# A change to a kernel

A Trainium2 kernel in raw Bass. Each change is traced through the code before it is run; then its result is given, and at the end why.

## The inputs

From the reference program:

~~~python
kernel_name = 'mk_adj_preln_d1_adj_r2_907318'
_drawn_inputs = setup_inputs
def setup_inputs(seed: int=0):
    np.random.seed(seed)
    _w = jnp.asarray
    def _rec_inputs():
        import jax
        import jax.numpy as jnp
        _gk = jax.random.key(seed)
        x = -0.0002928 + 1 * jax.random.normal(jax.random.fold_in(_gk, 1), (8192, 256), jnp.float32)
        _w = (1.0 + jnp.arange(8192, dtype=jnp.float32)) ** (-0.5)
        _w = _w / _w.mean()
        _pij = jnp.clip(0.000244141 * _w[:, None] * _w[None, :], 0.0, 1.0)
        _a = jax.random.uniform(jax.random.fold_in(_gk, 2), (8192, 8192)) < _pij
        adj = _a.astype(jnp.int32)
        return (x, adj)
    x, adj = _rec_inputs()
    def _L0_gnn_setup():
        import jax, jax.numpy as jnp
        import numpy as np
        N, D_IN, D_OUT = (4096, 256, 256)
        key = jax.random.key(seed)
        ks = jax.random.split(key, 8)
        scale_in = 1.0 / np.sqrt(D_IN)
        scale_cat = 1.0 / np.sqrt(2 * D_OUT)
        return {'x': jax.random.normal(ks[0], (N, D_IN), dtype=jnp.float32), 'adj': jax.random.randint(ks[1], (N, N), 0, 2, dtype=jnp.int32), 'W_self': jax.random.uniform(ks[2], (D_IN, D_OUT), jnp.float32, -scale_in, scale_in), 'b_self': jax.random.uniform(ks[3], (D_OUT,), jnp.float32, -scale_in, scale_in), 'W_nb': jax.random.uniform(ks[4], (D_IN, D_OUT), jnp.float32, -scale_in, scale_in), 'b_nb': jax.random.uniform(ks[5], (D_OUT,), jnp.float32, -scale_in, scale_in), 'W_comb': jax.random.uniform(ks[6], (2 * D_OUT, D_OUT), jnp.float32, -scale_cat, scale_cat), 'b_comb': jax.random.uniform(ks[7], (D_OUT,), jnp.float32, -scale_cat, scale_cat)}
    _L0_gnn_all = _L0_gnn_setup()
    _L0_gnn_in = {k: v for k, v in _L0_gnn_all.items() if k in ('W_self', 'b_self', 'W_nb', 'b_nb', 'W_comb', 'b_comb')}
    del _L0_gnn_all
    return {'x': x, 'adj': adj, 'L0_gnn_W_self': _L0_gnn_in['W_self'], 'L0_gnn_b_self': _L0_gnn_in['b_self'], 'L0_gnn_W_nb': _L0_gnn_in['W_nb'], 'L0_gnn_b_nb': _L0_gnn_in['b_nb'], 'L0_gnn_W_comb': _L0_gnn_in['W_comb'], 'L0_gnn_b_comb': _L0_gnn_in['b_comb']}
def setup_inputs(seed=0):
    import zlib
    import numpy as np
    out = dict(_drawn_inputs(seed))
    spreads = {}
    factors = {'L0_gnn_b_self': 5.996, 'L0_gnn_b_nb': 5.291, 'L0_gnn_b_comb': 3.152}
    for name, (base, spread) in spreads.items():
        noise = np.random.default_rng([zlib.crc32(name.encode()), seed]).standard_normal(out[name].shape)
        drawn = base * np.exp(spread * noise) if base else spread * noise
        out[name] = jnp.asarray(drawn.astype(out[name].dtype))
    for name, factor in factors.items():
        out[name] = (out[name] * factor).astype(out[name].dtype)
    return out
~~~

## The kernel

This version passes the check below.

~~~python
from contextlib import ExitStack
import concourse.bass as bass
from concourse import mybir
F32 = mybir.dt.float32
F16 = mybir.dt.float16
FP8 = mybir.dt.float8e4
I32 = mybir.dt.int32
U32 = mybir.dt.uint32
U8 = mybir.dt.uint8
ALU = mybir.AluOpType
ACT = mybir.ActivationFunctionType
P = 128
QUAD = 4
LANE = P // QUAD
SUB = 4
CHUNKS = 16
TILES = CHUNKS * SUB
PAIRS = TILES // 2
DONE = 16
ONE_BYTE = 32
EDGE = 2.0 ** -3
H_SCALE = 2.0 ** 11
W_SCALE = 2.0 ** 8
SELF_SCALE = 1.0 / (H_SCALE * W_SCALE)
Z_HELD = 2.0 ** 6
Z_SCALE = Z_HELD * SELF_SCALE
SUM_HELD = Z_HELD * EDGE
EPS = 1e-5
STAGES = 4
MASKS = 4
SLOTS = 4
XRING = 4
RING = 3
MASK_STEPS = (5, 11, 17, 23)
COUNT_STEPS = (PAIRS - 2, PAIRS - 1, PAIRS, PAIRS)
def graph_layer(nc, x, adj, w_self_t, w_nb_t, w_comb, b_cols_in, b_comb, out):
    D = w_comb.shape[1]
    HALVES = D // P
    SPAN = adj.shape[-1]
    assert D == 2 * P and SPAN * QUAD == TILES * P and adj.shape[0] == TILES * QUAD
    last = TILES - 1
    with ExitStack() as ctx:
        def sb(name, shape, dt):
            return ctx.enter_context(nc.sbuf_tensor(name, shape, dt))
        def sem(name):
            return ctx.enter_context(nc.semaphore(name))
        z16 = sb("z16", [P, TILES, 2 * D], F16)
        self_f = sb("self_f", [P, TILES, D], F32)
        stage = sb("stage", [P, STAGES, SPAN], I32)
        mask = sb("mask", [P, MASKS, SPAN], U8)
        mask_t = sb("mask_t", [P, SLOTS, CHUNKS, QUAD, LANE], U32)
        x_again = sb("x_again", [P, XRING, D], F32)
        part = sb("part", [P, D], F32)
        c_row = sb("c_row", [P, D], F32)
        fold = sb("fold", [P, LANE], F32)
        spread = sb("spread", [P, SLOTS, QUAD, LANE], F16)
        eight = sb("eight", [P, 2], F16)
        deg_part = sb("deg_part", [P, SLOTS, QUAD], F32)
        deg = sb("deg", [P, SLOTS], F32)
        rdeg = sb("rdeg", [P, SLOTS], F32)
        idle = x_again[:, XRING // 2:, :].rearrange("p i d -> p (i d)")
        ident = idle[:, 0:P]
        few = idle[:, P:2 * D]
        spare = mask_t[:, SLOTS - 2:, :, :, :].rearrange("p n c a l -> p (n c a l)").bitcast(F16)
        PAIR = 2 * 2 * HALVES * P
        h_t = spare[:, 0:RING * PAIR].rearrange("p (n i t h m) -> p n i t h m", n=RING, i=2, t=2, h=HALVES)
        w12 = spare[:, RING * PAIR:RING * PAIR + 4 * HALVES * D].rearrange("p (i h n) -> p i h n", i=2, h=HALVES)
        late = z16[:, 3 * TILES // 4:, :].rearrange("p t n -> p (t n)").bitcast(F32)
        cursor = [0]
        def early(n):
            cursor[0] += n
            assert cursor[0] <= TILES // 4 * D
            return late[:, cursor[0] - n:cursor[0]]
        ws_t = early(HALVES * D).rearrange("p (m k) -> p m k", m=HALVES)
        wn_t = early(HALVES * D).rearrange("p (m k) -> p m k", m=HALVES)
        wc = early(2 * HALVES * D).rearrange("p (h n) -> p h n", h=2 * HALVES)
        b_wide = early(2 * HALVES * P).rearrange("p (h m) -> p h m", h=2 * HALVES)
        bc_row = early(D)
        ones = early(P)
        b_cols = early(2 * HALVES)
        taken = [0]
        def small(n):
            taken[0] += n
            assert taken[0] <= 2 * D - P
            return few[:, taken[0] - n:taken[0]]
        stats = small(2 * SUB * 6).rearrange("p (e s k) -> p e s k", e=2, s=SUB)
        mean_var = small(CHUNKS * SUB * 2).rearrange("p (e s k) -> p e s k", e=CHUNKS, s=SUB)
        rstd = small(CHUNKS * SUB).rearrange("p (e s) -> p e s", e=CHUNKS)
        shift = small(CHUNKS * SUB).rearrange("p (e s) -> p e s", e=CHUNKS)
        var_s = small(2 * SUB).rearrange("p (e s) -> p e s", e=2)
        minus_mean = small(2 * SUB).rearrange("p (e s) -> p e s", e=2)
        power = small(SUB)
        turn_ps = [ctx.enter_context(nc.psum_tensor(f"turn_ps{n}", [P, 2 * D], F32)) for n in range(2)]
        pair_ps = [ctx.enter_context(nc.psum_tensor(f"pair_ps{n}", [P, 2, 2 * D], F32)) for n in range(RING)]
        acc = [pair_ps[2][:, 0, :], pair_ps[2][:, 1, :], pair_ps[0][:, 0, :], pair_ps[0][:, 1, :]]
        deg_ps = [turn_ps[0][:, 0:1], turn_ps[1][:, 0:1], pair_ps[1][:, 0, 0:1], pair_ps[1][:, 1, 0:1]]
        w_loaded = [sem(f"w_loaded{n}") for n in range(2)]
        b_loaded = sem("b_loaded")
        x_full = [sem(f"x_full{e}") for e in range(CHUNKS)]
        stage_full = [sem(f"stage_full{n}") for n in range(STAGES)]
        x_again_full = [sem(f"x_again_full{n}") for n in range(XRING)]
        zeroed = sem("zeroed")
        ident_ready = sem("ident_ready")
        fold_ready = sem("fold_ready")
        wide_ready = sem("wide_ready")
        w_product = sem("w_product")
        c_product = sem("c_product")
        w_high = sem("w_high")
        w_ready = sem("w_ready")
        c_ready = sem("c_ready")
        stats_done = sem("stats_done")
        aggr_done = sem("aggr_done")
        var_ready = sem("var_ready")
        rstd_ready = sem("rstd_ready")
        negated = sem("negated")
        shift_ready = sem("shift_ready")
        normed = sem("normed")
        h_turned = sem("h_turned")
        h_high = sem("h_high")
        h_low = sem("h_low")
        projected = sem("projected")
        z_high = sem("z_high")
        z_low = sem("z_low")
        self_copied = sem("self_copied")
        biased = sem("biased")
        masked = sem("masked")
        transposed = sem("transposed")
        counted = sem("counted")
        spread_ready = sem("spread_ready")
        deg_summed = sem("deg_summed")
        deg_clamped = sem("deg_clamped")
        rdeg_ready = sem("rdeg_ready")
        main_done = sem("main_done")
        low_added = sem("low_added")
        sum_read = sem("sum_read")
        out_ready = sem("out_ready")
        stored = sem("stored")
        block = ctx.enter_context(nc.Block())
        def chunk_of(t, e):
            return t[:, SUB * e:SUB * (e + 1), :]
        @block.sync
        def _(sp):
            def load_x(e):
                sp.dma_start(chunk_of(self_f, e).rearrange("p s d -> p (s d)"), x[e, :, :]).then_inc(x_full[e], DONE)
            def load_group(r, a):
                sp.dma_start(stage[:, a, :], adj[r * QUAD + a, :, :]).then_inc(stage_full[a], DONE)
            def load_tile(r):
                for a in range(QUAD):
                    sp.wait_ge(masked, r * QUAD + (a - STAGES + 1))
                    load_group(r, a)
            def store(r):
                sp.wait_ge(out_ready, r + 1)
                sp.dma_start(out[r, :, :], x_again[:, r % XRING, :]).then_inc(stored, DONE)
            load_x(0)
            for n, (dst, w) in enumerate(((ws_t, w_self_t), (wn_t, w_nb_t))):
                sp.dma_start(dst, w.rearrange("(h p) n -> p h n", p=P)).then_inc(w_loaded[n], DONE)
                half = slice(n * HALVES, (n + 1) * HALVES)
                sp.dma_start(wc[:, half, :], w_comb[n * D:(n + 1) * D, :].rearrange("(h p) n -> p h n", p=P)
                             ).then_inc(w_loaded[n], DONE)
            load_x(1)
            sp.dma_start(b_cols, b_cols_in[:, :]).then_inc(b_loaded, DONE)
            sp.dma_start(bc_row, b_comb.rearrange("(a n) -> a n", a=1).partition_broadcast(P)).then_inc(b_loaded, DONE)
            for e in range(2, 6):
                load_x(e)
            for a in range(QUAD):
                load_group(0, a)
                load_x(6 + a)
            for e in range(6 + QUAD, CHUNKS):
                load_x(e)
            for r in range(1, 3):
                load_tile(r)
            def x_tile(r):
                at = r % XRING
                sp.dma_start(x_again[:, at, :], x[r // SUB, :, (r % SUB) * D:(r % SUB + 1) * D]
                             ).then_inc(x_again_full[at], DONE)
            for r in range(3, 8):
                load_tile(r)
                if r - 3 >= XRING:
                    sp.wait_ge(stored, (r - 6) * DONE)
                x_tile(r - 3)
                if r >= 6:
                    store(r - 6)
            with sp.Fori(2, CHUNKS) as k:
                for n in range(SUB):
                    r = k * SUB + n
                    load_tile(r)
                    at, to = (n - 3) % SUB, (n - 6) % SUB
                    sp.wait_ge(stored, (r - 6) * DONE)
                    sp.dma_start(x_again[:, at, :], x[k - (1 if n < 3 else 0), :, at * D:(at + 1) * D]
                                 ).then_inc(x_again_full[at], DONE)
                    sp.wait_ge(out_ready, r - 5)
                    sp.dma_start(out[r - 6, :, :], x_again[:, to, :]).then_inc(stored, DONE)
            for r in range(TILES, TILES + 3):
                sp.wait_ge(stored, (r - 6) * DONE)
                x_tile(r - 3)
                store(r - 6)
            for r in range(TILES - 3, TILES):
                store(r)
            sp.wait_ge(stored, TILES * DONE)
        @block.gpsimd
        def _(pool):
            pool.memset(ident, 0.0).then_inc(zeroed, 1)
            pool.memset(power, -0.5).then_inc(zeroed, 1)
            pool.memset(ones, 1.0).then_inc(zeroed, 1)
            pool.memset(eight[:, :], SUM_HELD).then_inc(zeroed, 1)
            pool.wait_ge(zeroed, 4)
            pool.affine_select(out=ident, in_=ident, compare_op=ALU.not_equal, fill=1.0, base=0,
                               pattern=[[-1, P]], channel_multiplier=1).then_inc(ident_ready, 1)
            for e in range(CHUNKS):
                pool.wait_ge(aggr_done, SUB * (e + 1))
                pool.tensor_scalar(var_s[:, e % 2, :], mean_var[:, e, :, 1], EPS, H_SCALE ** -2,
                                   ALU.add, ALU.mult).then_inc(var_ready, 1)
                pool.tensor_scalar(minus_mean[:, e % 2, :], mean_var[:, e, :, 0], -1.0, None, ALU.mult).then_inc(negated, 1)
                pool.wait_ge(var_ready, e + 1)
                pool.tensor_tensor(rstd[:, e, :], var_s[:, e % 2, :], power, ALU.pow).then_inc(rstd_ready, 1)
                pool.wait_ge(rstd_ready, e + 1)
                pool.wait_ge(negated, e + 1)
                pool.tensor_tensor(shift[:, e, :], minus_mean[:, e % 2, :], rstd[:, e, :], ALU.mult).then_inc(shift_ready, 1)
        @block.scalar
        def _(act):
            def norm(j):
                e, s0 = divmod(2 * j, SUB)
                act.wait_ge(shift_ready, e + 1)
                for s in (s0, s0 + 1):
                    t = self_f[:, SUB * e + s, :]
                    act.activation(t, t, ACT.Relu, bias=shift[:, e, s:s + 1], scale=rstd[:, e, s:s + 1]
                                   ).then_inc(normed, 1)
            def high_of_h(j):
                act.wait_ge(h_turned, j + 1)
                if j >= RING:
                    act.wait_ge(projected, j - RING + 1)
                act.activation(h_t[:, j % RING, 0, :, :, :].rearrange("p t h m -> p (t h m)"), turn_ps[j % 2][:, :],
                               ACT.Copy).then_inc(h_high, 1)
            def high_of_z(j):
                act.activation(z16[:, 2 * j:2 * j + 2, 0:D], pair_ps[j % RING][:, :, D:2 * D], ACT.Copy, scale=Z_SCALE
                               ).then_inc(z_high, 1)
            def copy_self(j):
                act.wait_ge(projected, j + 1)
                act.activation(self_f[:, 2 * j:2 * j + 2, :], pair_ps[j % RING][:, :, 0:D], ACT.Copy, scale=SELF_SCALE
                               ).then_inc(self_copied, 1)
            def count(r, n, a):
                act.wait_ge(transposed, r * QUAD + (a + 1))
                act.activation(mask[:, a, :], mask[:, a, :], ACT.Copy,
                               accum_out=deg_part[:, n, a:a + 1]).then_inc(counted, 1)
            norm(0)
            norm(1)
            for n in range(2):
                act.wait_ge(w_product, n + 1)
                act.activation(w12[:, 0, :, n * D:(n + 1) * D],
                               pair_ps[1][:, n, :].rearrange("p (h d) -> p h d", h=HALVES), ACT.Copy, scale=W_SCALE
                               ).then_inc(w_high, 1)
            high_of_h(0)
            norm(2)
            for j in range(PAIRS + 1):
                if j + 1 < PAIRS:
                    high_of_h(j + 1)
                if j + 3 < PAIRS:
                    norm(j + 3)
                if j >= 1:
                    copy_self(j - 1)
                    high_of_z(j - 1)
                for a, at in enumerate(COUNT_STEPS):
                    if at == j:
                        count(0, 0, a)
            for r in range(1, SUB):
                for a in range(QUAD):
                    count(r, r, a)
            with act.Fori(1, CHUNKS) as k:
                for n in range(SUB):
                    r = k * SUB + n
                    act.wait_ge(spread_ready, r - 3)
                    for a in range(QUAD):
                        count(r, n, a)
        @block.tensor
        def _(pe):
            def turn(j):
                pe.wait_ge(normed, 2 * (j + 1))
                if j >= 2:
                    pe.wait_ge(h_low, j - 1)
                for t in range(2):
                    for half in range(HALVES):
                        at = (t * HALVES + half) * P
                        mm = pe.transpose(turn_ps[j % 2][:, at:at + P], self_f[:, 2 * j + t, half * P:(half + 1) * P],
                                          ident)
                mm.then_inc(h_turned, 1)
            TERMS = ((0, 0), (0, 1), (1, 0))
            def project(j):
                pe.wait_ge(h_low, j + 1)
                if j == 0:
                    pe.wait_ge(w_ready, 2)
                if j >= RING:
                    pe.wait_ge(z_low, j - RING + 1)
                    pe.wait_ge(self_copied, j - RING + 1)
                if j == 2:
                    pe.wait_ge(c_ready, 1)
                for t in range(2):
                    steps = [(half, i, w) for half in range(HALVES) for i, w in TERMS]
                    for at, (half, i, w) in enumerate(steps):
                        mm = pe.matmul(pair_ps[j % RING][:, t, :], h_t[:, j % RING, i, t, half, :], w12[:, w, half, :],
                                       start=(at == 0), stop=(at == len(steps) - 1))
                mm.then_inc(projected, 1)
            def sum_chunk(n, e):
                words = mask_t[:, n, e, :, :].rearrange("p a l -> p (a l)").bitcast(FP8)
                bytes_of = words.rearrange("p (i s) -> p i s", s=SUB)
                for s in range(SUB):
                    mm = pe.matmul(acc[n], bytes_of[:, :, s], z16[:, SUB * e + s, :],
                                   start=(e == 0 and s == 0), stop=(e == CHUNKS - 1 and s == SUB - 1))
                return mm
            def sum_degrees(r, n):
                pe.wait_ge(spread_ready, r + 1)
                pe.matmul(deg_ps[n], spread[:, n, :, :].rearrange("p a l -> p (a l)"), eight[:, 0:1],
                          start=True, stop=True).then_inc(deg_summed, 1)
            pe.wait_ge(ident_ready, 1)
            for n, w_t in enumerate((ws_t, wn_t)):
                pe.wait_ge(w_loaded[n], 2 * DONE)
                for kk in range(HALVES):
                    for m in range(HALVES):
                        mm = pe.matmul(pair_ps[1][:, n, kk * D:(kk + 1) * D], w_t[:, m, kk * P:(kk + 1) * P],
                                       wc[:, n * HALVES + m, :], start=(m == 0), stop=(m == HALVES - 1))
                mm.then_inc(w_product, 1)
            turn(0)
            turn(1)
            pe.wait_ge(wide_ready, 2 * HALVES)
            for m in range(2 * HALVES):
                mm = pe.matmul(pair_ps[2][:, 0, 0:D], b_wide[:, m, :], wc[:, m, :],
                               start=(m == 0), stop=(m == 2 * HALVES - 1))
            mm.then_inc(c_product, 1)
            for j in range(PAIRS):
                if j + 2 < PAIRS:
                    turn(j + 2)
                project(j)
            def tile(r, n, counts=()):
                pe.wait_ge(transposed, (r + 1) * QUAD)
                if not isinstance(r, int) or r >= SUB:
                    pe.wait_ge(sum_read, r - 3)
                    sum_degrees(r - 1, (n - 1) % SUB)
                if isinstance(r, int) and r == 0:
                    pe.wait_ge(z_low, PAIRS - 2)
                    pe.wait_ge(self_copied, PAIRS - 2)
                for e in range(CHUNKS):
                    if isinstance(r, int) and r == 0 and e == CHUNKS - 1:
                        pe.wait_ge(z_low, PAIRS)
                        pe.wait_ge(self_copied, PAIRS)
                    if e == CHUNKS - 4:
                        for d in counts:
                            sum_degrees(d, d % SUB)
                    mm = sum_chunk(n, e)
                mm.then_inc(main_done, 1)
            tile(0, 0)
            tile(1, 1)
            tile(2, 2, (0,))
            tile(3, 3, (1, 2))
            with pe.Fori(1, CHUNKS - 1) as k:
                for n in range(SUB):
                    tile(k * SUB + n, n)
            for n in range(SUB):
                tile(last - SUB + 1 + n, n, (last,) if n == SUB - 1 else ())
        @block.vector
        def _(dve):
            def form_mask(r, a, first=False):
                dve.wait_ge(stage_full[a], (r + 1) * DONE)
                if not first:
                    dve.wait_ge(counted, r * QUAD + (a - MASKS + 1))
                dve.tensor_scalar(mask[:, a, :], stage[:, a, :], 0.0, float(ONE_BYTE),
                                  ALU.is_gt, ALU.mult).then_inc(masked, 1)
            def turn_mask(r, n, a):
                dve.wait_ge(masked, r * QUAD + (a + 1))
                src = mask[:, a, :].bitcast(U32).rearrange("p (c l) -> p c l", l=LANE)
                dve.transpose(mask_t[:, n, :, a, :], src).then_inc(transposed, 1)
            def stats_of(p):
                e, s0 = divmod(2 * p, SUB)
                if s0 == 0:
                    dve.wait_ge(x_full[e], DONE)
                    if e >= 2:
                        dve.wait_ge(aggr_done, SUB * (e - 1))
                for s in (s0, s0 + 1):
                    dve.bn_stats(stats[:, e % 2, s, :], self_f[:, SUB * e + s, :]).then_inc(stats_done, 1)
                dve.wait_ge(stats_done, 2 * (p + 1))
                for s in (s0, s0 + 1):
                    dve.bn_aggr(mean_var[:, e, s, :], stats[:, e % 2, s, :]).then_inc(aggr_done, 1)
            def low_of_h(j):
                flat = "p t h m -> p (t h m)"
                dve.wait_ge(h_high, j + 1)
                dve.scalar_tensor_tensor(h_t[:, j % RING, 1, :, :, :].rearrange(flat), turn_ps[j % 2][:, :], 1.0,
                                         h_t[:, j % RING, 0, :, :, :].rearrange(flat), ALU.mult, ALU.subtract
                                         ).then_inc(h_low, 1)
            def low_of_z(j):
                dve.wait_ge(z_high, j + 1)
                dve.scalar_tensor_tensor(z16[:, 2 * j:2 * j + 2, D:2 * D], pair_ps[j % RING][:, :, D:2 * D], Z_SCALE,
                                         z16[:, 2 * j:2 * j + 2, 0:D], ALU.mult, ALU.subtract).then_inc(z_low, 1)
            def spread_counts(r, n):
                dve.wait_ge(counted, (r + 1) * QUAD)
                if not isinstance(r, int) or r >= SLOTS:
                    dve.wait_ge(deg_summed, r - (SLOTS - 1))
                dve.scalar_tensor_tensor(
                    spread[:, n, :, :], deg_part[:, n, :].rearrange("p (a o) -> p a o", o=1).to_broadcast([P, QUAD, LANE]),
                    1.0 / ONE_BYTE, fold[:, :].rearrange("p (o l) -> p o l", o=1).to_broadcast([P, QUAD, LANE]),
                    ALU.mult, ALU.mult).then_inc(spread_ready, 1)
            def own_of(r):
                return self_f[:, bass.ds(r, 1), :].rearrange("p o d -> p (o d)")
            def add_bias(r):
                dve.tensor_tensor(own_of(r), own_of(r), c_row[:, :], ALU.add).then_inc(biased, 1)
            def finish(r, n):
                dve.wait_ge(deg_summed, r + 1)
                dve.tensor_scalar(deg[:, n:n + 1], deg_ps[n], SUM_HELD, None, ALU.max).then_inc(deg_clamped, 1)
                dve.wait_ge(deg_clamped, r + 1)
                dve.reciprocal(rdeg[:, n:n + 1], deg[:, n:n + 1]).then_inc(rdeg_ready, 1)
                dve.wait_ge(main_done, r + 1)
                dve.wait_ge(rdeg_ready, r + 1)
                own = own_of(r)
                dve.wait_ge(biased, r + 1)
                dve.scalar_tensor_tensor(part[:, :], acc[n][:, D:2 * D], rdeg[:, n:n + 1], own, ALU.mult, ALU.add
                                         ).then_inc(low_added, 1)
                dve.wait_ge(low_added, r + 1)
                dve.scalar_tensor_tensor(part[:, :], acc[n][:, 0:D], rdeg[:, n:n + 1], part[:, :], ALU.mult, ALU.add
                                         ).then_inc(sum_read, 1)
                dve.wait_ge(sum_read, r + 1)
                dve.scalar_tensor_tensor(x_again[:, n, :], part[:, :], 0.0, x_again[:, n, :], ALU.max, ALU.add
                                         ).then_inc(out_ready, 1)
            def w_low(n):
                dve.wait_ge(w_high, n + 1)
                dve.scalar_tensor_tensor(w12[:, 1, :, n * D:(n + 1) * D],
                                         pair_ps[1][:, n, :].rearrange("p (h d) -> p h d", h=HALVES), W_SCALE,
                                         w12[:, 0, :, n * D:(n + 1) * D], ALU.mult, ALU.subtract).then_inc(w_ready, 1)
            for p in range(4):
                stats_of(p)
            dve.wait_ge(ident_ready, 1)
            for q in range(QUAD):
                rows = slice(LANE * q, LANE * (q + 1))
                dve.tensor_copy(fold[rows, :], ident[rows, rows]).then_inc(fold_ready, 1)
            dve.wait_ge(b_loaded, 2 * DONE)
            for m in range(2 * HALVES):
                dve.tensor_copy(b_wide[:, m, :], b_cols[:, m:m + 1].to_broadcast([P, P])).then_inc(wide_ready, 1)
            w_low(0)
            w_low(1)
            low_of_h(0)
            for p in range(4, 6):
                stats_of(p)
            dve.wait_ge(c_product, 1)
            dve.tensor_tensor(c_row[:, :], pair_ps[2][:, 0, 0:D], bc_row, ALU.add).then_inc(c_ready, 1)
            for j in range(PAIRS + 2):
                if j + 1 < PAIRS:
                    low_of_h(j + 1)
                if j >= 2:
                    low_of_z(j - 2)
                if j + 6 < PAIRS:
                    stats_of(j + 6)
                if j in MASK_STEPS:
                    a = MASK_STEPS.index(j)
                    form_mask(0, a, first=True)
                    turn_mask(0, 0, a)
            dve.wait_ge(self_copied, PAIRS)
            dve.wait_ge(fold_ready, QUAD)
            dve.wait_ge(c_ready, 1)
            def row_tile(r, n, chunk):
                full = not isinstance(r, int) or r >= SUB
                form_mask(r, 0)
                if full:
                    dve.wait_ge(main_done, r - 3)
                turn_mask(r, n, 0)
                form_mask(r, 1)
                if full:
                    spread_counts(r - 1, (n - 1) % SUB)
                turn_mask(r, n, 1)
                form_mask(r, 2)
                turn_mask(r, n, 2)
                if full:
                    dve.wait_ge(x_again_full[n], chunk * DONE)
                    finish(r - SUB, n)
                form_mask(r, 3)
                turn_mask(r, n, 3)
                add_bias(r)
            for r in range(1, SUB):
                row_tile(r, r, 0)
                spread_counts(r - 1, r - 1)
            add_bias(0)
            for n in range(SUB):
                row_tile(SUB + n, n, 1)
            with dve.Fori(2, CHUNKS) as k:
                for n in range(SUB):
                    row_tile(k * SUB + n, n, k)
            spread_counts(last, last % SUB)
            for n in range(SUB):
                dve.wait_ge(x_again_full[n], CHUNKS * DONE)
                finish(TILES - SUB + n, n)
_INS = ["x", "adj", "L0_gnn_W_self", "L0_gnn_W_nb", "L0_gnn_W_comb", "biases", "L0_gnn_b_comb"]
def kernel(**inputs):
    import numpy as np
    import concourse.bacc as bacc
    from concourse.bass_utils import run_bass_kernel_spmd
    nc = bacc.Bacc("TRN2", target_bir_lowering=False, num_devices=1)
    arrays, args = {}, []
    for name in _INS:
        if name == "biases":
            a = np.concatenate([inputs["L0_gnn_b_self"], inputs["L0_gnn_b_nb"]]).reshape(-1, P).transpose(1, 0)
        else:
            a = inputs[name]
        if name in ("L0_gnn_W_self", "L0_gnn_W_nb"):
            a = a.transpose(1, 0)
        if name == "adj":
            a = a.reshape(QUAD, CHUNKS, LANE, SUB, QUAD, -1).transpose(1, 3, 0, 4, 2, 5)
            a = a.reshape(TILES * QUAD, P, -1)
        if name == "x":
            a = a.reshape(QUAD, CHUNKS, LANE, -1).transpose(1, 0, 2, 3).reshape(CHUNKS, P, -1)
        a = np.ascontiguousarray(a)
        arrays[f"in_{name}_dram"] = a
        args.append(nc.dram_tensor(f"in_{name}_dram", a.shape, mybir.dt.from_np(a.dtype), kind="ExternalInput").ap())
    out = nc.dram_tensor("out_0_dram", (TILES, P, inputs["x"].shape[1]), F32, kind="ExternalOutput").ap()
    graph_layer(nc, *args, out)
    r = run_bass_kernel_spmd(nc, [arrays], core_ids=[0])
    out = r.results[0]["out_0_dram"].reshape(CHUNKS, SUB, QUAD, LANE, -1).transpose(2, 0, 3, 1, 4)
    return out.reshape(inputs["x"].shape)
~~~

## The check

Each version is built for the chip and then run in the instruction-level simulator with its race detector on. The run must end, and the outputs must be finite and agree with the reference within bounds. A version can fail by a data race, a semaphore race, a deadlock, NaN or inf, wrong values, a read of memory that it has not written, or a refusal by the build. The simulator fills memory that was never written with NaN and refuses most reads of bytes that still belong to an earlier tile.

## Change 1, to the kernel above

~~~diff
--- before.py
+++ after.py
@@ -31,6 +31,9 @@
 SLOTS = 4
 XRING = 4
 RING = 3
+PLACES = 4
+HALVED = 3
+LOAD_STEPS = (1, 7, 13, 19)
 MASK_STEPS = (5, 11, 17, 23)
 COUNT_STEPS = (PAIRS - 2, PAIRS - 1, PAIRS, PAIRS)
 def graph_layer(nc, x, adj, w_self_t, w_nb_t, w_comb, b_cols_in, b_comb, out):
@@ -63,8 +66,11 @@
         few = idle[:, P:2 * D]
         spare = mask_t[:, SLOTS - 2:, :, :, :].rearrange("p n c a l -> p (n c a l)").bitcast(F16)
         PAIR = 2 * 2 * HALVES * P
-        h_t = spare[:, 0:RING * PAIR].rearrange("p (n i t h m) -> p n i t h m", n=RING, i=2, t=2, h=HALVES)
-        w12 = spare[:, RING * PAIR:RING * PAIR + 4 * HALVES * D].rearrange("p (i h n) -> p i h n", i=2, h=HALVES)
+        W_AT = PLACES * PAIR
+        H_AT = W_AT + 4 * HALVES * D
+        h_t = spare[:, 0:W_AT].rearrange("p (n t i h m) -> p n t i h m", n=PLACES, t=2, i=2, h=HALVES)
+        w12 = spare[:, W_AT:H_AT].rearrange("p (i h n) -> p i h n", i=2, h=HALVES)
+        h16 = spare[:, H_AT:H_AT + HALVED * 2 * D].rearrange("p (n i d) -> p n i d", n=HALVED, i=2)
         late = z16[:, 3 * TILES // 4:, :].rearrange("p t n -> p (t n)").bitcast(F32)
         cursor = [0]
         def early(n):
@@ -118,6 +124,9 @@
         h_turned = sem("h_turned")
         h_high = sem("h_high")
         h_low = sem("h_low")
+        h_cast = sem("h_cast")
+        h_rest = sem("h_rest")
+        h_moved = [sem(f"h_moved{n}") for n in range(PLACES)]
         projected = sem("projected")
         z_high = sem("z_high")
         z_low = sem("z_low")
@@ -151,6 +160,15 @@
             def store(r):
                 sp.wait_ge(out_ready, r + 1)
                 sp.dma_start(out[r, :, :], x_again[:, r % XRING, :]).then_inc(stored, DONE)
+            def move(j):
+                at = j % PLACES
+                sp.wait_ge(h_rest, j + 1)
+                if j >= PLACES:
+                    sp.wait_ge(projected, j - PLACES + 1)
+                    sp.wait_ge(h_moved[at], (j // PLACES) * DONE)
+                sp.dma_start_transpose(h_t[:, at, 1, :, :, :].rearrange("p i h m -> p (i h) m"),
+                                       h16[:, j % HALVED, :, :].rearrange("p i d -> p (i d)")
+                                       ).then_inc(h_moved[at], DONE)
             load_x(0)
             for n, (dst, w) in enumerate(((ws_t, w_self_t), (wn_t, w_nb_t))):
                 sp.dma_start(dst, w.rearrange("(h p) n -> p h n", p=P)).then_inc(w_loaded[n], DONE)
@@ -160,13 +178,15 @@
             load_x(1)
             sp.dma_start(b_cols, b_cols_in[:, :]).then_inc(b_loaded, DONE)
             sp.dma_start(bc_row, b_comb.rearrange("(a n) -> a n", a=1).partition_broadcast(P)).then_inc(b_loaded, DONE)
-            for e in range(2, 6):
+            for e in range(2, 5):
                 load_x(e)
-            for a in range(QUAD):
-                load_group(0, a)
-                load_x(6 + a)
-            for e in range(6 + QUAD, CHUNKS):
-                load_x(e)
+            for j in range(PAIRS):
+                e = j // 2 + 5
+                if j % 2 == 0 and e < CHUNKS:
+                    load_x(e)
+                if j in LOAD_STEPS:
+                    load_group(0, LOAD_STEPS.index(j))
+                move(j)
             for r in range(1, 3):
                 load_tile(r)
             def x_tile(r):
@@ -206,7 +226,7 @@
             pool.wait_ge(zeroed, 4)
             pool.affine_select(out=ident, in_=ident, compare_op=ALU.not_equal, fill=1.0, base=0,
                                pattern=[[-1, P]], channel_multiplier=1).then_inc(ident_ready, 1)
-            for e in range(CHUNKS):
+            def rstd_of(e):
                 pool.wait_ge(aggr_done, SUB * (e + 1))
                 pool.tensor_scalar(var_s[:, e % 2, :], mean_var[:, e, :, 1], EPS, H_SCALE ** -2,
                                    ALU.add, ALU.mult).then_inc(var_ready, 1)
@@ -216,6 +236,20 @@
                 pool.wait_ge(rstd_ready, e + 1)
                 pool.wait_ge(negated, e + 1)
                 pool.tensor_tensor(shift[:, e, :], minus_mean[:, e % 2, :], rstd[:, e, :], ALU.mult).then_inc(shift_ready, 1)
+            def cast(j):
+                pool.wait_ge(normed, 2 * (j + 1))
+                if j >= HALVED:
+                    before = j - HALVED
+                    pool.wait_ge(h_moved[before % PLACES], (before // PLACES + 1) * DONE)
+                pool.tensor_copy(h16[:, j % HALVED, 0, :], self_f[:, 2 * j + 1, :]).then_inc(h_cast, 1)
+            rstd_of(0)
+            rstd_of(1)
+            for j in range(PAIRS):
+                cast(j)
+                if j == 0:
+                    rstd_of(2)
+                if j >= 4 and j % 2 == 0 and j // 2 + 1 < CHUNKS:
+                    rstd_of(j // 2 + 1)
         @block.scalar
         def _(act):
             def norm(j):
@@ -227,9 +261,9 @@
                                    ).then_inc(normed, 1)
             def high_of_h(j):
                 act.wait_ge(h_turned, j + 1)
-                if j >= RING:
-                    act.wait_ge(projected, j - RING + 1)
-                act.activation(h_t[:, j % RING, 0, :, :, :].rearrange("p t h m -> p (t h m)"), turn_ps[j % 2][:, :],
+                if j >= PLACES:
+                    act.wait_ge(projected, j - PLACES + 1)
+                act.activation(h_t[:, j % PLACES, 0, 0, :, :].rearrange("p h m -> p (h m)"), turn_ps[j % 2][:, 0:D],
                                ACT.Copy).then_inc(h_high, 1)
             def high_of_z(j):
                 act.activation(z16[:, 2 * j:2 * j + 2, 0:D], pair_ps[j % RING][:, :, D:2 * D], ACT.Copy, scale=Z_SCALE
@@ -251,11 +285,12 @@
                                ).then_inc(w_high, 1)
             high_of_h(0)
             norm(2)
+            norm(3)
             for j in range(PAIRS + 1):
                 if j + 1 < PAIRS:
                     high_of_h(j + 1)
-                if j + 3 < PAIRS:
-                    norm(j + 3)
+                if j + 4 < PAIRS:
+                    norm(j + 4)
                 if j >= 1:
                     copy_self(j - 1)
                     high_of_z(j - 1)
@@ -277,15 +312,14 @@
                 pe.wait_ge(normed, 2 * (j + 1))
                 if j >= 2:
                     pe.wait_ge(h_low, j - 1)
-                for t in range(2):
-                    for half in range(HALVES):
-                        at = (t * HALVES + half) * P
-                        mm = pe.transpose(turn_ps[j % 2][:, at:at + P], self_f[:, 2 * j + t, half * P:(half + 1) * P],
-                                          ident)
+                for half in range(HALVES):
+                    mm = pe.transpose(turn_ps[j % 2][:, half * P:(half + 1) * P],
+                                      self_f[:, 2 * j, half * P:(half + 1) * P], ident)
                 mm.then_inc(h_turned, 1)
             TERMS = ((0, 0), (0, 1), (1, 0))
             def project(j):
                 pe.wait_ge(h_low, j + 1)
+                pe.wait_ge(h_moved[j % PLACES], (j // PLACES + 1) * DONE)
                 if j == 0:
                     pe.wait_ge(w_ready, 2)
                 if j >= RING:
@@ -296,7 +330,7 @@
                 for t in range(2):
                     steps = [(half, i, w) for half in range(HALVES) for i, w in TERMS]
                     for at, (half, i, w) in enumerate(steps):
-                        mm = pe.matmul(pair_ps[j % RING][:, t, :], h_t[:, j % RING, i, t, half, :], w12[:, w, half, :],
+                        mm = pe.matmul(pair_ps[j % RING][:, t, :], h_t[:, j % PLACES, t, i, half, :], w12[:, w, half, :],
                                        start=(at == 0), stop=(at == len(steps) - 1))
                 mm.then_inc(projected, 1)
             def sum_chunk(n, e):
@@ -379,11 +413,15 @@
                 for s in (s0, s0 + 1):
                     dve.bn_aggr(mean_var[:, e, s, :], stats[:, e % 2, s, :]).then_inc(aggr_done, 1)
             def low_of_h(j):
-                flat = "p t h m -> p (t h m)"
+                flat = "p h m -> p (h m)"
                 dve.wait_ge(h_high, j + 1)
-                dve.scalar_tensor_tensor(h_t[:, j % RING, 1, :, :, :].rearrange(flat), turn_ps[j % 2][:, :], 1.0,
-                                         h_t[:, j % RING, 0, :, :, :].rearrange(flat), ALU.mult, ALU.subtract
+                dve.scalar_tensor_tensor(h_t[:, j % PLACES, 0, 1, :, :].rearrange(flat), turn_ps[j % 2][:, 0:D], 1.0,
+                                         h_t[:, j % PLACES, 0, 0, :, :].rearrange(flat), ALU.mult, ALU.subtract
                                          ).then_inc(h_low, 1)
+            def rest_of_h(j):
+                dve.wait_ge(h_cast, j + 1)
+                dve.scalar_tensor_tensor(h16[:, j % HALVED, 1, :], self_f[:, 2 * j + 1, :], 1.0,
+                                         h16[:, j % HALVED, 0, :], ALU.mult, ALU.subtract).then_inc(h_rest, 1)
             def low_of_z(j):
                 dve.wait_ge(z_high, j + 1)
                 dve.scalar_tensor_tensor(z16[:, 2 * j:2 * j + 2, D:2 * D], pair_ps[j % RING][:, :, D:2 * D], Z_SCALE,
@@ -432,15 +470,20 @@
             for m in range(2 * HALVES):
                 dve.tensor_copy(b_wide[:, m, :], b_cols[:, m:m + 1].to_broadcast([P, P])).then_inc(wide_ready, 1)
             w_low(0)
+            rest_of_h(0)
             w_low(1)
             low_of_h(0)
             for p in range(4, 6):
                 stats_of(p)
+            rest_of_h(1)
+            rest_of_h(2)
             dve.wait_ge(c_product, 1)
             dve.tensor_tensor(c_row[:, :], pair_ps[2][:, 0, 0:D], bc_row, ALU.add).then_inc(c_ready, 1)
             for j in range(PAIRS + 2):
                 if j + 1 < PAIRS:
                     low_of_h(j + 1)
+                if j + 3 < PAIRS:
+                    rest_of_h(j + 3)
                 if j >= 2:
                     low_of_z(j - 2)
                 if j + 6 < PAIRS:
@@ -470,10 +513,10 @@
                 form_mask(r, 3)
                 turn_mask(r, n, 3)
                 add_bias(r)
+            add_bias(0)
             for r in range(1, SUB):
                 row_tile(r, r, 0)
                 spread_counts(r - 1, r - 1)
-            add_bias(0)
             for n in range(SUB):
                 row_tile(SUB + n, n, 1)
             with dve.Fori(2, CHUNKS) as k:
~~~

### Trace

1. Hunks in order.
   - Constants: `PLACES = 4`, `HALVED = 3`, `LOAD_STEPS`.
   - `spare` layout: `h_t` gets 4 places and the order `n t i h m`. `w12` moves, and `h16` is new.
   - New semaphores `h_cast`, `h_rest`, `h_moved[4]`.
   - Sync: `move(j)` transposes by DMA. Loads of x chunks 5..15 and of adjacency group 0 are interleaved with it.
   - Pool: `rstd_of` is interleaved with `cast(j)`.
   - Scalar: `high_of_h` covers only t=0, and norm runs one pair further ahead.
   - Tensor: `turn` handles tile 2j only, and `project` waits on `h_moved`.
   - Vector: `low_of_h` is halved, `rest_of_h` is added, and `add_bias(0)` moves earlier.

2. Space inside `spare`. Two `mask_t` slots hold 2*16*4*32 uint32 = 16384 B = 8192 fp16 per partition. `PAIR` = 1024, so `W_AT` = 4096, `H_AT` = 4096+2048 = 6144, and `h16` ends at 6144+3*512 = 7680. This fits and nothing overlaps. No SBUF tensor is added.

3. Is the transpose legal? Source `h16[:, j % HALVED, :, :]` is [128, 512] fp16. Destination `"p i h m -> p (i h) m"` is [128, 4, 128], contiguous because t now stands outside i. The DMA page of the Trainium skill asks for an SP or ACT queue, an SBUF destination, a 2-byte dtype, partitions a multiple of 16 and 32-byte alignment. The queue is sync. Offsets inside `spare` are 12288+1024*slot bytes for the source and 2048*at+1024 for the destination, all multiples of 32. Only sync transposes, so the two-stream corruption that page warns of cannot arise, and there is no remote traffic. How the call maps a four-block source is not printed. The natural mapping, destination [k, c, m] = source [m, 128c+k], matches the shapes.

4. Do values reach the right place? Block c = 2i+h holds part i, half h, so `h_t[k, at, 1, i, h, m]` = part i of row m, feature 128h+k. `project` reads `h_t[:, j % PLACES, t, i, half, :]` as the stationary operand [k, m] with `w12[:, w, half, :]`. For t=0, `turn` puts half h at columns 128h, and `high_of_h` writes `[.., 0, 0, :, :]` as (h m). Both agree. `cast` rounds h to fp16 and `rest_of_h` computes h*1.0 minus that, as the ScalarE/VectorE pair did. Magnitudes near 2^11 times a few fit fp16.

5. Who writes `h16` before each read, and is reuse guarded? `cast(j)` waits `normed >= 2(j+1)`, which covers tile 2j+1. `rest_of_h(j)` waits `h_cast >= j+1`, and `move(j)` waits `h_rest >= j+1`. For j=3, slot 0: `before`=0, wait `h_moved[0] >= 16`. For j=17: before=14, `h_moved[2] >= 64`; moves 2, 6, 10, 14 give exactly 64. For j=31: before=28, `h_moved[0] >= 128`; moves 0..28 in fours are 8 transfers. `rest_of_h` inherits the guard through `h_cast`.

6. Can an `h_moved` wait be met by a mixture of transfers? `move(4)` waits `h_moved[0] >= 16` and `projected >= 1` before issuing on the same semaphore. `move(j+4)` cannot issue before `project(j)` finished, and `project(j)` already waited. The later cast's wait concerns j-3. The next user of that semaphore is move(j+1), which needs `h_rest >= j+2` and hence cast(j+1), behind cast(j) on Pool. No two are in flight on one semaphore.

7. `h_t` reuse. Place 0 at j=4: both `high_of_h(4)` and `move(4)` wait `projected >= 1`. `low_of_h(4)` follows `h_high`. At j=31 the wait is `projected >= 28`, which is project(27), same place 3. Closed.

8. `self_f[:, 2j+1]` is now read by Pool and Vector, not TensorE. Could `copy_self(j)` overwrite it early? It waits `projected >= j+1`. `project(j)` waits `h_moved`, the DMA waited `h_rest`, and that waited `h_cast`. The chain covers both readers. The even tile is read by `turn`, earlier on TensorE and consumed through `h_low`.

9. `mask_t` slots 2 and 3 first become masks in row tiles 2 and 3, after `dve.wait_ge(self_copied, PAIRS)`. That implies all 32 projections, thus all 32 moves and every `w12` and `h16` read. Closed.

10. Startup deadlock? Vector runs stats 0..3 (aggr 8), so Pool finishes rstd 0 and 1. Scalar norms pairs 0 and 1, and Pool does cast(0). `rest_of_h(0)` needs only that. Pool then stops in rstd_of(2) for aggr 12. Vector supplies stats 4, 5 before `rest_of_h(1)`, and w_low(1) and low_of_h(0) before them need only Scalar and TensorE. Scalar's norm(2) and norm(3) need `shift_ready` 2, present. cast(1), cast(2) follow, so rest 1 and 2 pass.

11. Loop start, j=0: `rest_of_h(3)` needs norm(3), already issued, and move(0), whose h_rest 1 exists. At j=1: cast(4) needs norm(4), in Scalar's trip 0, and move(1). rstd_of(3) after cast(4) needs aggr 16, from stats 7 at Vector's trip 1. At j=2, rest_of_h(5) finds it.

12. Middle trip j=12: `low_of_h(13)` needs Scalar's trip 11 finished, including copy_self(10). project(10) needs h_low 11, z_low 8 (Vector trip 9) and move(10), whose h_rest 11 came at trip 7. `rest_of_h(15)` needs cast(15). The latest Pool work before it is rstd_of(8) after cast(14), needing stats 17, done at trip 11. norm(15) sits in Scalar's trip 11. cast(15) needs move(12), which needs project(8). All lie behind. Last trips: rest_of_h(31) runs at j=28 and needs cast(31); rstd_of(15) follows cast(28), its stats 31 come from trip 25.

13. Do the delayed loads close a circle? Chunk e is issued before move(2(e-5)). Stats 2e run at Vector trip 2e-6, while Sync needs only move(2e-11), whose h_rest came at trip 2e-14. For e=15: issued at Sync 20, used at trip 24. Adjacency groups issue at 1, 7, 13, 19 and are used at 5, 11, 17, 23. Group 3 needs move(18), whose rest is at trip 15. Sync's remaining `load_tile(1)` waits `masked`, which Vector reaches independently. No circle.

14. PSUM: `turn_ps[j % 2]` is half used. `turn(j)` still waits `h_low >= j-1`, covering the Scalar and Vector readers of j-2. `deg_ps` columns come much later.

15. `add_bias(0)` now precedes row tile 1, after the waits on `self_copied`, `c_ready` and `fold_ready`. Increments of `biased` now fall in tile order 0, 1, 2, so `finish(r)` waiting `biased >= r+1` names its own tile. The move strengthens the order.

16. Pool's `tensor_copy` takes SBUF fp32 to SBUF fp16, which is legal. All two-input Vector additions start at partition 0, so the mixed-quadrant hang does not apply.

17. No fault was found. The riskiest new access is the transpose write into `h_t[:, at, 1]`, closed by `sp.wait_ge(projected, j - PLACES + 1)` before it and `pe.wait_ge(h_moved[j % PLACES], ...)` after it. What remains uncertain is the builder's acceptance of the four-block form. The forecast is that it passes.

Verdict before the run: it passes the check (chance of passing: 83 in 100).

### Result

The version passed the check. It also gave the right result on a Trainium2 chip.

## Why change 1 passed

A near version deadlocked:

~~~text
DeadlockException: Deadlock detected!
simulate(): machine quiescent with 27 timeline(s) still parked — deadlock:
  core 0 I-1196: parked on SemWait { wait: SyncWait { sync_type: semaphore, id: 145, ant_name: Some("h_low"), wait_mode: sem_ge_imm, wait_value: Some(1), wait_reg: None }, receive_overhead_ns: 29 }
  core 0 I-2706: parked on SemWait { wait: SyncWait { sync_type: semaphore, id: 146, ant_name: Some("h_cast"), wait_mode: sem_ge_imm, wait_value: Some(1), wait_reg: None }, receive_overhead_ns: 7 }
[cut]
~~~

From that version to this one:

~~~diff
--- before.py
+++ after.py
@@ -243,10 +243,12 @@
                     pool.wait_ge(h_moved[before % PLACES], (before // PLACES + 1) * DONE)
                 pool.tensor_copy(h16[:, j % HALVED, 0, :], self_f[:, 2 * j + 1, :]).then_inc(h_cast, 1)
-            for e in range(3):
-                rstd_of(e)
+            rstd_of(0)
+            rstd_of(1)
             for j in range(PAIRS):
                 cast(j)
-                if j % 2 and j // 2 + 3 < CHUNKS:
-                    rstd_of(j // 2 + 3)
+                if j == 0:
+                    rstd_of(2)
+                if j >= 4 and j % 2 == 0 and j // 2 + 1 < CHUNKS:
+                    rstd_of(j // 2 + 1)
         @block.scalar
         def _(act):
~~~

The easiest place to break was Pool's queue order against Vector's. Vector runs `stats_of` for pairs 0 to 3, which brings `aggr_done` to 8. It then reaches `rest_of_h(0)`, which waits for `h_cast` 1, and only afterwards runs `for p in range(4, 6)`.

The near version ran `for e in range(3): rstd_of(e)` before any cast. `rstd_of(2)` waits for `aggr_done` 12, which needs pairs 4 and 5, so `cast(0)` behind it never issued. I-2706, parked on `h_cast` at 1, is that Vector wait. I-1196, parked on `h_low` at 1, is likely `turn(2)`, because `low_of_h(0)` stands behind `rest_of_h(0)`.

This version issues `rstd_of(0)`, `rstd_of(1)`, `cast(0)`, and only then `rstd_of(2)`.

The near version's loop held a second cycle, not run: `rstd_of(3)` after `cast(1)` needs `aggr_done` 16, from pair 7 at Vector's trip 1, while Vector waits in `rest_of_h(2)` for `cast(2)`. Here `rstd_of(3)` follows `cast(4)`, which `rest_of_h(4)` at trip 1 needs before pair 7. The rule comes from the code's program order and waits; the message confirms the first cycle.

The trace in hindsight. The forecast was right. Step 10 decided it: it follows `cast(0)` ahead of "rstd_of(2) for aggr 12", the very order the near version lacked. Step 11 closes the second place, `rstd_of(3)` after `cast(4)` with `aggr_done` 16. Recounted, the semaphore values, offsets and trips in steps 2, 3, 5, 7, 12 and 13 agree with the code. Step 3 rested on a guess about the four-block transpose mapping, and it counted alignment only inside `spare`; step 17 kept the builder's acceptance open. The correct result in the simulator and on the chip settles mapping and acceptance for this call. Step 17 named the transpose as the riskiest access, though the near version failed on Pool order.

To carry over. When new work is interleaved on an in-order queue that both feeds and waits for another engine, list both queues in order and check that each wait's producer is not behind an instruction needing something later on the waiting queue; repeat this for the prologue and first loop trips.
